# Fewer embedding fields served by the on-chip one-hot lookup, with the remaining fields gathered and transposed

A Trainium2 kernel in raw Bass, reviewed for correctness before it was run.

## The reference

~~~python
import numpy as np
import jax
import jax.numpy as jnp
def _softmax(x, axis=-1):
    return jax.nn.softmax(x, axis=axis)
def _gelu(x):
    return jax.nn.gelu(x, approximate=True)
def _silu(x):
    return jax.nn.silu(x)
def _sigmoid(x):
    return jax.nn.sigmoid(x)
def _layernorm(x, axis=-1, eps=1e-05):
    m = jnp.mean(x, axis=axis, keepdims=True)
    v = jnp.var(x, axis=axis, keepdims=True)
    return (x - m) / jnp.sqrt(v + eps)
def _scatter_add(tgt, idx, src, axis=0):
    return tgt.at[idx].add(src)
def _segment_sum(src, seg, n):
    return jax.ops.segment_sum(src, seg, n)
kernel_name = 'mk_dlrm_tower_d1_rec_r8_80108f'
def setup_inputs(seed: int=0):
    np.random.seed(seed)
    _w = jnp.asarray
    def _rec_inputs():
        import jax
        import jax.numpy as jnp
        _tk = jax.random.key(seed)
        ids = jnp.stack([jax.random.randint(jax.random.fold_in(_tk, 200 + f), (2048,), 0, v, jnp.int32) for f, v in enumerate([1250, 125000, 1000, 1000, 12500, 1000, 12500, 1000, 1250, 1000, 1250, 1250, 1250, 1000, 1250, 1250, 1250, 1000, 1000, 1000, 12500, 1000, 1000, 1250, 1250, 12500])], axis=1)
        tbl_0 = 0.05 * jax.random.normal(jax.random.fold_in(_tk, 500 + 0), (1250, 128), jnp.float32)
        tbl_1 = 0.05 * jax.random.normal(jax.random.fold_in(_tk, 500 + 1), (125000, 128), jnp.float32)
        tbl_2 = 0.05 * jax.random.normal(jax.random.fold_in(_tk, 500 + 2), (1000, 128), jnp.float32)
        tbl_3 = 0.05 * jax.random.normal(jax.random.fold_in(_tk, 500 + 3), (1000, 128), jnp.float32)
        tbl_4 = 0.05 * jax.random.normal(jax.random.fold_in(_tk, 500 + 4), (12500, 128), jnp.float32)
        tbl_5 = 0.05 * jax.random.normal(jax.random.fold_in(_tk, 500 + 5), (1000, 128), jnp.float32)
        tbl_6 = 0.05 * jax.random.normal(jax.random.fold_in(_tk, 500 + 6), (12500, 128), jnp.float32)
        tbl_7 = 0.05 * jax.random.normal(jax.random.fold_in(_tk, 500 + 7), (1000, 128), jnp.float32)
        tbl_8 = 0.05 * jax.random.normal(jax.random.fold_in(_tk, 500 + 8), (1250, 128), jnp.float32)
        tbl_9 = 0.05 * jax.random.normal(jax.random.fold_in(_tk, 500 + 9), (1000, 128), jnp.float32)
        tbl_10 = 0.05 * jax.random.normal(jax.random.fold_in(_tk, 500 + 10), (1250, 128), jnp.float32)
        tbl_11 = 0.05 * jax.random.normal(jax.random.fold_in(_tk, 500 + 11), (1250, 128), jnp.float32)
        tbl_12 = 0.05 * jax.random.normal(jax.random.fold_in(_tk, 500 + 12), (1250, 128), jnp.float32)
        tbl_13 = 0.05 * jax.random.normal(jax.random.fold_in(_tk, 500 + 13), (1000, 128), jnp.float32)
        tbl_14 = 0.05 * jax.random.normal(jax.random.fold_in(_tk, 500 + 14), (1250, 128), jnp.float32)
        tbl_15 = 0.05 * jax.random.normal(jax.random.fold_in(_tk, 500 + 15), (1250, 128), jnp.float32)
        tbl_16 = 0.05 * jax.random.normal(jax.random.fold_in(_tk, 500 + 16), (1250, 128), jnp.float32)
        tbl_17 = 0.05 * jax.random.normal(jax.random.fold_in(_tk, 500 + 17), (1000, 128), jnp.float32)
        tbl_18 = 0.05 * jax.random.normal(jax.random.fold_in(_tk, 500 + 18), (1000, 128), jnp.float32)
        tbl_19 = 0.05 * jax.random.normal(jax.random.fold_in(_tk, 500 + 19), (1000, 128), jnp.float32)
        tbl_20 = 0.05 * jax.random.normal(jax.random.fold_in(_tk, 500 + 20), (12500, 128), jnp.float32)
        tbl_21 = 0.05 * jax.random.normal(jax.random.fold_in(_tk, 500 + 21), (1000, 128), jnp.float32)
        tbl_22 = 0.05 * jax.random.normal(jax.random.fold_in(_tk, 500 + 22), (1000, 128), jnp.float32)
        tbl_23 = 0.05 * jax.random.normal(jax.random.fold_in(_tk, 500 + 23), (1250, 128), jnp.float32)
        tbl_24 = 0.05 * jax.random.normal(jax.random.fold_in(_tk, 500 + 24), (1250, 128), jnp.float32)
        tbl_25 = 0.05 * jax.random.normal(jax.random.fold_in(_tk, 500 + 25), (12500, 128), jnp.float32)
        _rk = jax.random.fold_in(_tk, 7)
        r_dense_features = -0.000520686 + 1.00062 * jax.random.normal(jax.random.fold_in(_rk, 101), (2048, 128), jnp.float32)
        W_top1 = 0.0405887 * jax.random.normal(jax.random.fold_in(_tk, 801), (607, 512), jnp.float32)
        W_top2 = 0.0441942 * jax.random.normal(jax.random.fold_in(_tk, 802), (512, 256), jnp.float32)
        W_top3 = 0.0625 * jax.random.normal(jax.random.fold_in(_tk, 803), (256, 1), jnp.float32)
        b_top1 = jnp.zeros((512,), jnp.float32)
        b_top2 = jnp.zeros((256,), jnp.float32)
        return (r_dense_features, ids, tbl_0, tbl_1, tbl_2, tbl_3, tbl_4, tbl_5, tbl_6, tbl_7, tbl_8, tbl_9, tbl_10, tbl_11, tbl_12, tbl_13, tbl_14, tbl_15, tbl_16, tbl_17, tbl_18, tbl_19, tbl_20, tbl_21, tbl_22, tbl_23, tbl_24, tbl_25, W_top1, b_top1, W_top2, b_top2, W_top3)
    r_dense_features, ids, tbl_0, tbl_1, tbl_2, tbl_3, tbl_4, tbl_5, tbl_6, tbl_7, tbl_8, tbl_9, tbl_10, tbl_11, tbl_12, tbl_13, tbl_14, tbl_15, tbl_16, tbl_17, tbl_18, tbl_19, tbl_20, tbl_21, tbl_22, tbl_23, tbl_24, tbl_25, W_top1, b_top1, W_top2, b_top2, W_top3 = _rec_inputs()
    def _L0_rec_setup():
        import jax, jax.numpy as jnp
        import numpy as np
        B, F, D = (2048, 26, 128)
        key = jax.random.key(seed)
        k1, k2 = jax.random.split(key)
        dense_features = jax.random.normal(k1, (B, D), dtype=jnp.float32)
        sparse_values = jax.random.normal(k2, (B, F, D), dtype=jnp.float32)
        return {'dense_features': dense_features, 'sparse_values': sparse_values}
    _L0_rec_all = _L0_rec_setup()
    _L0_rec_in = {k: v for k, v in _L0_rec_all.items() if k in ()}
    del _L0_rec_all
    return {'r_dense_features': r_dense_features, 'ids': ids, 'tbl_0': tbl_0, 'tbl_1': tbl_1, 'tbl_2': tbl_2, 'tbl_3': tbl_3, 'tbl_4': tbl_4, 'tbl_5': tbl_5, 'tbl_6': tbl_6, 'tbl_7': tbl_7, 'tbl_8': tbl_8, 'tbl_9': tbl_9, 'tbl_10': tbl_10, 'tbl_11': tbl_11, 'tbl_12': tbl_12, 'tbl_13': tbl_13, 'tbl_14': tbl_14, 'tbl_15': tbl_15, 'tbl_16': tbl_16, 'tbl_17': tbl_17, 'tbl_18': tbl_18, 'tbl_19': tbl_19, 'tbl_20': tbl_20, 'tbl_21': tbl_21, 'tbl_22': tbl_22, 'tbl_23': tbl_23, 'tbl_24': tbl_24, 'tbl_25': tbl_25, 'W_top1': W_top1, 'b_top1': b_top1, 'W_top2': W_top2, 'b_top2': b_top2, 'W_top3': W_top3}
def reference(r_dense_features, ids, tbl_0, tbl_1, tbl_2, tbl_3, tbl_4, tbl_5, tbl_6, tbl_7, tbl_8, tbl_9, tbl_10, tbl_11, tbl_12, tbl_13, tbl_14, tbl_15, tbl_16, tbl_17, tbl_18, tbl_19, tbl_20, tbl_21, tbl_22, tbl_23, tbl_24, tbl_25, W_top1, b_top1, W_top2, b_top2, W_top3):
    import jax
    import jax.numpy as jnp
    def _L0_rec_ref(dense_features, sparse_values):
        import jax, jax.numpy as jnp
        import numpy as np
        B, F, D = (2048, 26, 128)
        sd = jnp.einsum('bfd,bd->bf', sparse_values, dense_features)
        ss = jnp.einsum('bfd,bgd->bfg', sparse_values, sparse_values)
        iu, ju = jnp.triu_indices(F, k=1)
        pairs = ss[:, iu, ju]
        return jnp.concatenate([dense_features, sd, pairs], axis=1)
    e = jnp.stack([tbl_0[ids[:, 0]], tbl_1[ids[:, 1]], tbl_2[ids[:, 2]], tbl_3[ids[:, 3]], tbl_4[ids[:, 4]], tbl_5[ids[:, 5]], tbl_6[ids[:, 6]], tbl_7[ids[:, 7]], tbl_8[ids[:, 8]], tbl_9[ids[:, 9]], tbl_10[ids[:, 10]], tbl_11[ids[:, 11]], tbl_12[ids[:, 12]], tbl_13[ids[:, 13]], tbl_14[ids[:, 14]], tbl_15[ids[:, 15]], tbl_16[ids[:, 16]], tbl_17[ids[:, 17]], tbl_18[ids[:, 18]], tbl_19[ids[:, 19]], tbl_20[ids[:, 20]], tbl_21[ids[:, 21]], tbl_22[ids[:, 22]], tbl_23[ids[:, 23]], tbl_24[ids[:, 24]], tbl_25[ids[:, 25]]], axis=1)
    z = _L0_rec_ref(r_dense_features, e)
    z = z.reshape(z.shape[0], -1)
    h = jnp.concatenate([z, r_dense_features], axis=1)
    h = jnp.maximum(h @ W_top1 + b_top1, 0.0)
    h = jnp.maximum(h @ W_top2 + b_top2, 0.0)
    y = h @ W_top3
    return y
_drawn_inputs = setup_inputs
def setup_inputs(seed=0):
    import zlib
    import numpy as np
    out = dict(_drawn_inputs(seed))
    spreads = {'b_top1': (0.0, 0.1), 'b_top2': (0.0, 0.1)}
    factors = {}
    for name, (base, spread) in spreads.items():
        noise = np.random.default_rng([zlib.crc32(name.encode()), seed]).standard_normal(out[name].shape)
        drawn = base * np.exp(spread * noise) if base else spread * noise
        out[name] = jnp.asarray(drawn.astype(out[name].dtype))
    for name, factor in factors.items():
        out[name] = (out[name] * factor).astype(out[name].dtype)
    return out
~~~

## The kernel before

This version passed the check below.

~~~python
from contextlib import ExitStack
import concourse.bass as bass
from concourse import mybir
P = 128
Q = 32
F32 = mybir.dt.float32
F32R = mybir.dt.float32r
I32 = mybir.dt.int32
ACT = mybir.ActivationFunctionType
ALU = mybir.AluOpType
PICKED = (2, 3, 17)
def runs(fields):
    out = []
    for at, f in enumerate(fields):
        if out and out[-1][1] + out[-1][2] == f:
            out[-1][2] += 1
        else:
            out.append([at, f, 1])
    return out
def part(n, places, i):
    return range(n * i // places, n * (i + 1) // places)
def dlrm_tower(nc, dense, ids, ids_t, tables, w_top1, b_top1, w_top2, b_top2, w_top3, out):
    B, D = dense.shape
    F = len(tables)
    NF = F + 1
    H1, H2 = w_top1.shape[1], w_top2.shape[1]
    U = 4
    BS = U * P
    BLOCKS = B // BS
    NG = 4
    NCOL = 28
    CH = NCOL // 4
    UG = 8
    UNITS = P // (NG * UG)
    N1, N2 = H1 // P, H2 // P
    turned = [f for f in range(NF) if f not in PICKED]
    TG = 4
    TGROUPS = -(-len(turned) // TG)
    NT = TGROUPS * U // 2
    NP = len(PICKED)
    V = tables[PICKED[0]].shape[0]
    VC = 8
    VP = V // VC
    RING = 4
    LOOKS = NP * VC
    TILE_LOOKS = 1
    TILE_PLACES = 2 + UNITS
    LAYER_LOOKS = LOOKS - U * TILE_LOOKS
    L1_PLACES = 3
    LAYER_PLACES = 1 + N1 * L1_PLACES + 1 + N1 + 1
    assert all(tables[f].shape[0] == V for f in PICKED) and V == VC * VP and VP <= P and VC % RING == 0
    assert D == P and F < NCOL <= Q and B == BLOCKS * BS and TGROUPS * U % 2 == 0 and BLOCKS > 1
    with ExitStack() as ctx:
        def sb(name, shape, dt=F32):
            return ctx.enter_context(nc.sbuf_tensor(name, shape, dt))
        def psum(name, shape):
            return ctx.enter_context(nc.psum_tensor(name, shape, F32))
        def sem(name):
            return ctx.enter_context(nc.semaphore(name))
        ident = sb("ident", [P, P])
        ids_sb = sb("ids_sb", [P, B // P, F], I32)
        ids_now = sb("ids_now", [P, U, F], I32)
        rows = sb("rows", [P, U, len(turned), D])
        xt = sb("xt", [P, P, Q])
        looked = sb("looked", [P, 2, NP, BS])
        raw = sb("raw", [VP, 2, VC, D])
        tbl_hi = sb("tbl_hi", [VP, 2, VC, D], F32R)
        tbl_lo = sb("tbl_lo", [VP, 2, VC, D], F32R)
        ids_row = sb("ids_row", [P, 2, BS], I32)
        onehot = sb("onehot", [VP, RING, BS], F32R)
        row_no = sb("row_no", [P, VC])
        feat = sb("feat", [P, CH, P])
        feat_hi = sb("feat_hi", [P, CH, BS], F32R)
        feat_lo = sb("feat_lo", [P, CH, BS], F32R)
        x_hi = sb("x_hi", [P, BS], F32R)
        x_lo = sb("x_lo", [P, BS], F32R)
        w1_hi = sb("w1_hi", [P, CH, H1], F32R)
        w1_lo = sb("w1_lo", [P, CH, H1], F32R)
        w1x_hi = sb("w1x_hi", [P, H1], F32R)
        w1x_lo = sb("w1x_lo", [P, H1], F32R)
        w2 = sb("w2", [P, N1, H2])
        w3 = sb("w3", [P, N2])
        b1 = sb("b1", [P, N1])
        b2 = sb("b2", [P, N2])
        h1 = sb("h1", [P, N1, BS])
        h2 = sb("h2", [P, N2, BS])
        y = sb("y", [1, BS])
        late = U - 2
        assert 2 * len(turned) * D >= (CH + 2) * H1
        w1_raw = rows[:, late:U].rearrange("p u f d -> p (u f d)")[:, 0:(CH + 2) * H1]\
            .rearrange("p (c n) -> p c n", n=H1)
        ps_t = [psum(f"ps_t{i}", [P, TG * P]) for i in range(2)]
        ps_g = [psum(f"ps_g{i}", [P, UG, P]) for i in range(2)]
        ps_m, ps_l = psum("ps_m", [P, BS]), psum("ps_l", [P, BS])
        ident_zero, ident_ready = sem("ident_zero"), sem("ident_ready")
        row_no_ready = sem("row_no_ready")
        pads_ready = sem("pads_ready")
        w1_zero, w1_loaded, wx_loaded = sem("w1_zero"), sem("w1_loaded"), sem("wx_loaded")
        wx_summed, w1_hi_ready, w1_lo_ready = sem("wx_summed"), sem("w1_hi_ready"), sem("w1_lo_ready")
        wr_loaded = sem("wr_loaded")
        ids_loaded, ids_copied = sem("ids_loaded"), sem("ids_copied")
        tiles_begun = sem("tiles_begun")
        dense_loaded = [sem(f"dense_loaded{u}") for u in range(U)]
        gathered = [sem(f"gathered{u}") for u in range(U)]
        slot_free = sem("slot_free")
        raw_loaded = [sem(f"raw_loaded{i}") for i in range(2)]
        hi_ready, lo_ready = sem("hi_ready"), sem("lo_ready")
        onehot_ready = sem("onehot_ready")
        onehot_begun = sem("onehot_begun")
        l_ready, l_free = sem("l_ready"), sem("l_free")
        m_ready, m_free = sem("m_ready"), sem("m_free")
        filled = sem("filled")
        t_ready = [sem(f"t_ready{i}") for i in range(2)]
        t_free = [sem(f"t_free{i}") for i in range(2)]
        g_ready = sem("g_ready")
        g_free = [sem(f"g_free{i}") for i in range(2)]
        f_hi_ready, f_lo_ready = sem("f_hi_ready"), sem("f_lo_ready")
        y_stored = sem("y_stored")
        block = ctx.enter_context(nc.Block())
        def pair_row(a, b):
            return D + F + a * (F - 1) - a * (a - 1) // 2 + b - a - 1
        def before(k):
            return 2 if k >= 2 else k + NP - max(x for x in range(NP) if x % 2 == k % 2)
        def turns_done(i, s, u):
            return NT * s + len(range(i, TGROUPS * (u + 1), 2)) + 1
        def tile_looks(u, i):
            return [u * TILE_LOOKS + x for x in part(TILE_LOOKS, TILE_PLACES, i)]
        def layer_looks(i):
            return [U * TILE_LOOKS + x for x in part(LAYER_LOOKS, LAYER_PLACES, i)]
        @block.gpsimd
        def _(pool):
            pool.wait_ge(ident_zero, 1)
            nc.gpsimd.affine_select(out=ident[:, :], in_=ident[:, :], compare_op=ALU.not_equal, fill=1.0,
                                    base=0, pattern=[[-1, P]], channel_multiplier=1).then_inc(ident_ready, 1)
            nc.gpsimd.iota(row_no[:, :], pattern=[[1, VC]], base=0, channel_multiplier=VC,
                           allow_small_or_imprecise_dtypes=True).then_inc(row_no_ready, 1)
            pool.wait_ge(ids_loaded, 16)
            with pool.Fori(0, BLOCKS) as s:
                for u in range(U):
                    pool.wait_ge(slot_free, U * s + u + 1)
                    nc.gpsimd.tensor_copy(ids_now[:, u, :], ids_sb[:, U * s + u, :]).then_inc(ids_copied, 1)
                    pool.wait_ge(ids_copied, U * s + u + 1)
                    pool.sem_inc(tiles_begun, 1)
                    for at, f in enumerate(turned[:-1]):
                        pool.indirect_dma_start(
                            rows[:, u, at, :], None, tables[f],
                            bass.IndirectOffsetOnAxis(ids_now[:, u, f:f + 1], 0)).then_inc(gathered[u], 16)
        @block.sync
        def _(sp):
            def load_lookup(blk, k, first=False):
                b, f = k % 2, PICKED[k]
                if not (first and k < 2):
                    sp.wait_ge(onehot_ready, VC * (NP * blk + k - before(k) + 1))
                src = tables[f].rearrange("(p c) d -> p c d", c=VC)
                most = VP // 16 * 16
                sp.dma_start(raw[0:most, b], src[0:most]).then_inc(raw_loaded[b], 16)
                sp.dma_start(raw[most:VP, b], src[most:VP]).then_inc(raw_loaded[b], 16)
                sp.dma_start(ids_row[:, b, :], ids_t[f:f + 1, bass.ds(blk * BS, BS)].broadcast_to([P, BS]))\
                    .then_inc(raw_loaded[b], 16)
            sp.dma_start(ids_sb[:, :, :], ids.rearrange("(t p) f -> p t f", p=P)).then_inc(ids_loaded, 16)
            for k in range(NP):
                load_lookup(0, k, first=True)
            with sp.Fori(0, BLOCKS - 1) as s:
                for k in range(NP):
                    load_lookup(s + 1, k)
            sp.wait_ge(y_stored, 16 * (BLOCKS + 1))
        def move_transposed(eng, copy, parity, s, u, groups):
            for k in groups:
                m = TGROUPS * u + k
                if m % 2 != parity:
                    continue
                group = turned[TG * k:TG * k + TG]
                eng.wait_ge(t_ready[parity], NT * s + m // 2 + 1)
                for at, f, n in runs(group):
                    last = copy(xt[:, :, f:f + n],
                                ps_t[parity][:, at * P:(at + n) * P].rearrange("p (f b) -> p b f", f=n))
                last.then_inc(t_free[parity], 1)
        def move_gram(eng, copy, mine, quads, s, u, v):
            eng.wait_ge(g_ready, UNITS * (U * s + u) + v + 1)
            for q in quads:
                for j in range(4):
                    src = ps_g[v % 2][Q * q:Q * q + Q, :, q * NCOL:(q + 1) * NCOL]\
                        .rearrange("p i (c j) -> p j i c", j=4)[:, j]
                    b = v * NG * UG + q
                    dst = feat[Q * j:Q * j + Q, :, b:b + NG * (UG - 1) + 1:NG].rearrange("p c i -> p i c")
                    last = copy(dst, src)
            last.then_inc(g_free[mine], 1)
        @block.vector
        def _(dve):
            def move_looked(blk, k):
                dve.wait_ge(l_ready, NP * blk + k + 1)
                nc.vector.tensor_copy(looked[:, blk % 2, k, :], ps_l[:, :]).then_inc(l_free, 1)
            def make_onehots(blk, chunks):
                for x in chunks:
                    k, c = divmod(x, VC)
                    b = k % 2
                    if c == 0:
                        dve.wait_ge(hi_ready, NP * blk + k + 1)
                        nc.vector.tensor_tensor(tbl_lo[:, b], raw[:, b], tbl_hi[:, b].bitcast(F32),
                                                ALU.subtract).then_inc(lo_ready, 1)
                    dve.wait_ge(onehot_begun, LOOKS * blk + x + 1)
                    nc.vector.tensor_tensor(onehot[:, c % RING, :], ids_row[0:VP, b, :],
                                            row_no[0:VP, c:c + 1].broadcast_to([VP, BS]),
                                            ALU.is_equal).then_inc(onehot_ready, 1)
                    if c == 0 and k > 0:
                        move_looked(blk, k - 1)
            def block_steps(s, look):
                def split_feat(u):
                    dve.wait_ge(f_hi_ready, U * s + u + 1)
                    nc.vector.tensor_tensor(feat_lo[:, :, u * P:(u + 1) * P], feat[:, :, :],
                                            feat_hi[:, :, u * P:(u + 1) * P].bitcast(F32),
                                            ALU.subtract).then_inc(f_lo_ready, 1)
                for u in range(U):
                    move_transposed(dve, nc.vector.tensor_copy, 0, s, u, range(2))
                    if look:
                        make_onehots(s + 1, tile_looks(u, 0))
                    move_transposed(dve, nc.vector.tensor_copy, 0, s, u, range(2, 4))
                    if look:
                        make_onehots(s + 1, tile_looks(u, 1))
                    move_transposed(dve, nc.vector.tensor_copy, 0, s, u, range(4, TGROUPS))
                    if u > 0:
                        split_feat(u - 1)
                    dve.wait_ge(t_free[1], turns_done(1, s, u))
                    bs = slice(u * P, (u + 1) * P)
                    nc.vector.tensor_tensor(x_lo[:, bs], xt[:, :, F], x_hi[:, bs].bitcast(F32), ALU.subtract)
                    for v in range(UNITS):
                        if look:
                            make_onehots(s + 1, tile_looks(u, 2 + v))
                        if u > 0 and v == 0:
                            dve.wait_ge(f_lo_ready, U * s + u)
                        move_gram(dve, nc.vector.tensor_copy, 0, (0, 1), s, u, v)
                if look:
                    make_onehots(s + 1, layer_looks(0))
                split_feat(U - 1)
                if look:
                    for i in range(1, LAYER_PLACES):
                        make_onehots(s + 1, layer_looks(i))
                    move_looked(s + 1, NP - 1)
                else:
                    for k, (dst, bias) in enumerate([(h1[:, 1], b1[:, 1:2]), (h1[:, 3], b1[:, 3:4]),
                                                     (h2[:, 1], b2[:, 1:2])]):
                        dve.wait_ge(l_ready, NP * BLOCKS + k + 1)
                        nc.vector.tensor_scalar(dst, ps_l[:, :], bias, 0.0, ALU.add, ALU.max)\
                            .then_inc(l_free, 1)
            nc.vector.memset(ident[:, :], 0.0).then_inc(ident_zero, 1)
            dve.sem_inc(slot_free, late)
            dve.sem_inc(t_free[0], 1)
            dve.sem_inc(g_free[0], 2)
            dve.sem_inc(l_free, 1)
            dve.sem_inc(onehot_begun, RING - 1)
            nc.vector.memset(w1_raw[:, 0:CH, :], 0.0).then_inc(w1_zero, 1)
            nc.vector.memset(xt[:, :, NF:Q], 0.0).then_inc(pads_ready, 1)
            dve.wait_ge(row_no_ready, 1)
            make_onehots(0, range(LOOKS // 2))
            dve.wait_ge(wx_loaded, 32)
            nc.vector.tensor_tensor(w1_raw[:, CH, :], w1_raw[:, CH, :], w1_raw[:, CH + 1, :], ALU.add)\
                .then_inc(wx_summed, 1)
            dve.wait_ge(w1_hi_ready, 2)
            nc.vector.tensor_tensor(w1_lo[:, :, :], w1_raw[:, 0:CH, :], w1_hi[:, :, :].bitcast(F32),
                                    ALU.subtract).then_inc(w1_lo_ready, 1)
            nc.vector.tensor_tensor(w1x_lo[:, :], w1_raw[:, CH, :], w1x_hi[:, :].bitcast(F32), ALU.subtract)\
                .then_inc(w1_lo_ready, 1)
            dve.wait_ge(w1_lo_ready, 2)
            dve.sem_inc(slot_free, U - late)
            make_onehots(0, range(LOOKS // 2, LOOKS))
            move_looked(0, NP - 1)
            dve.wait_ge(wr_loaded, 16 * (N1 + N2 + N2 + 1))
            with dve.Fori(0, BLOCKS - 1) as s:
                block_steps(s, True)
            block_steps(BLOCKS - 1, False)
        @block.scalar
        def _(act):
            def split_table(blk, k, first=False):
                b = k % 2
                act.wait_ge(raw_loaded[b], 48 * (len(range(b, NP, 2)) * blk + k // 2 + 1))
                if not (first and k < 2):
                    act.wait_ge(l_ready, NP * blk + k - before(k) + 1)
                nc.scalar.copy(tbl_hi[:, b], raw[:, b]).then_inc(hi_ready, 1)
            def split_tables(blk, chunks, first=False):
                for x in chunks:
                    if x % VC == VC // 2 and x // VC + 1 < NP:
                        split_table(blk, x // VC + 1, first)
            def load_dense(s, u):
                act.dma_start(rows[:, u, len(turned) - 1, :], dense[bass.ds(s * BS + u * P, P), :])\
                    .then_inc(dense_loaded[u], 16)
            def block_steps(s, look):
                def split_feat(u):
                    for i in range(2):
                        act.wait_ge(g_free[i], UNITS * (U * s + u + 1) + 2)
                    nc.scalar.copy(feat_hi[:, :, u * P:(u + 1) * P], feat[:, :, :]).then_inc(f_hi_ready, 1)
                if look:
                    split_table(s + 1, 0)
                for u in range(U):
                    bs = slice(u * P, (u + 1) * P)
                    for i in range(2):
                        if look:
                            split_tables(s + 1, tile_looks(u, i))
                    move_transposed(act, nc.scalar.copy, 1, s, u, range(2))
                    if u > 0:
                        split_feat(u - 1)
                    move_transposed(act, nc.scalar.copy, 1, s, u, range(2, TGROUPS - 2))
                    act.wait_ge(l_free, NP * (s + 1) + 1)
                    for at, f, n in runs(PICKED):
                        last = nc.scalar.copy(xt[:, :, f:f + n],
                                              looked[:, s % 2, at:at + n, bs].rearrange("p f b -> p b f"))
                    last.then_inc(filled, 1)
                    m = TGROUPS * (u + 1) - 1
                    at = len(turned) - 1 - TG * (TGROUPS - 1)
                    act.wait_ge(t_ready[m % 2], NT * s + m // 2 + 1)
                    nc.scalar.copy(x_hi[:, bs], ps_t[m % 2][:, at * P:(at + 1) * P])
                    move_transposed(act, nc.scalar.copy, 1, s, u, range(TGROUPS - 2, TGROUPS))
                    for v in range(UNITS):
                        if look:
                            split_tables(s + 1, tile_looks(u, 2 + v))
                        if v == 0:
                            if u > 0:
                                act.wait_ge(f_lo_ready, U * s + u)
                        move_gram(act, nc.scalar.copy, 1, (2, 3), s, u, v)
                    if look:
                        load_dense(s + 1, u)
                split_feat(U - 1)
                outs = [(h1[:, n], b1[:, n:n + 1]) for n in range(N1)] + [(h2[:, n], b2[:, n:n + 1])
                                                                        for n in range(N2)]
                done = (N1 + N2 + 1) * s
                place = 0
                if look:
                    split_tables(s + 1, layer_looks(0))
                    place = 1
                for k, (dst, bias) in enumerate(outs):
                    if not look and k % 2:
                        continue
                    if look:
                        n = L1_PLACES if k < N1 else N1 // N2
                        if k == N1:
                            n += 1
                        for i in range(n):
                            split_tables(s + 1, layer_looks(place + i))
                        place += n
                    done = done + 1
                    act.wait_ge(m_ready, done)
                    nc.scalar.activation(dst, ps_m[:, :], ACT.Relu, bias=bias).then_inc(m_free, 1)
                if look:
                    split_tables(s + 1, layer_looks(place))
                    assert place + 1 == LAYER_PLACES
                act.wait_ge(m_ready, done + 1)
                act.wait_ge(y_stored, 16 * (s + 1))
                nc.scalar.copy(y[:, :], ps_m[0:1, :]).then_inc(m_free, 1)
                act.wait_ge(m_free, done + 2)
                act.dma_start(out[bass.ds(s * BS, BS), :].rearrange("b o -> o b"), y[:, :]).then_inc(y_stored, 16)
            act.sem_inc(t_free[1], 1)
            act.sem_inc(g_free[1], 2)
            act.sem_inc(m_free, 1)
            act.sem_inc(y_stored, 16)
            for u in range(late):
                load_dense(0, u)
            split_table(0, 0, first=True)
            act.dma_start(w1_raw[:, CH, :], w_top1[0:D, :]).then_inc(wx_loaded, 16)
            act.dma_start(w1_raw[:, CH + 1, :], w_top1[w_top1.shape[0] - D:, :]).then_inc(wx_loaded, 16)
            act.wait_ge(w1_zero, 1)
            for a in range(F - 1):
                c, j = a // 4, a % 4
                act.dma_start(w1_raw[Q * j + a + 1:Q * j + F, c, :],
                              w_top1[pair_row(a, a + 1):pair_row(a, F - 1) + 1, :]).then_inc(w1_loaded, 16)
            for j in range(4):
                n = len(range(j, F, 4))
                act.dma_start(w1_raw[Q * j + F:Q * j + F + 1, 0:n, :],
                              w_top1[D + j:D + F:4, :].unsqueeze(0)).then_inc(w1_loaded, 16)
            act.dma_start(w2[:, :, :], w_top2.rearrange("(k p) n -> p k n", p=P)).then_inc(wr_loaded, 16)
            for k in range(N2):
                act.dma_start(w3[:, k:k + 1], w_top3[k * P:(k + 1) * P, :]).then_inc(wr_loaded, 16)
            for k in range(N1):
                act.dma_start(b1[:, k:k + 1], b_top1[k * P:(k + 1) * P].unsqueeze(1)).then_inc(wr_loaded, 16)
            for k in range(N2):
                act.dma_start(b2[:, k:k + 1], b_top2[k * P:(k + 1) * P].unsqueeze(1)).then_inc(wr_loaded, 16)
            split_tables(0, range(LOOKS // 2), first=True)
            act.wait_ge(w1_loaded, 16 * (F - 1 + 4))
            nc.scalar.copy(w1_hi[:, :, :], w1_raw[:, 0:CH, :]).then_inc(w1_hi_ready, 1)
            act.wait_ge(wx_summed, 1)
            nc.scalar.copy(w1x_hi[:, :], w1_raw[:, CH, :]).then_inc(w1_hi_ready, 1)
            split_tables(0, range(LOOKS // 2, LOOKS), first=True)
            act.wait_ge(w1_lo_ready, 2)
            for u in range(late, U):
                load_dense(0, u)
            act.wait_ge(wr_loaded, 16 * (N1 + N2 + N2 + 1))
            with act.Fori(0, BLOCKS - 1) as s:
                block_steps(s, True)
            block_steps(BLOCKS - 1, False)
        @block.tensor
        def _(pe):
            def look_up(blk, chunks):
                for x in chunks:
                    k, c = divmod(x, VC)
                    b = k % 2
                    if c == 0:
                        pe.wait_ge(l_free, NP * blk + k + 1)
                        pe.wait_ge(lo_ready, NP * blk + k + 1)
                    pe.wait_ge(onehot_ready, LOOKS * blk + x + 1)
                    nc.tensor.matmul(ps_l[:, :], tbl_hi[:, b, c, :], onehot[:, c % RING, :],
                                     start=(c == 0), stop=False).then_inc(onehot_begun, 1)
                    last = nc.tensor.matmul(ps_l[:, :], tbl_lo[:, b, c, :], onehot[:, c % RING, :],
                                            start=False, stop=(c == VC - 1))
                    if c == VC - 1:
                        last.then_inc(l_ready, 1)
            def block_steps(s, look):
                for u in range(U):
                    pe.wait_ge(dense_loaded[u], 16 * (s + 1))
                    pe.wait_ge(gathered[u], 16 * (len(turned) - 1) * (s + 1))
                    for k in range(TGROUPS):
                        m = TGROUPS * u + k
                        pe.wait_ge(t_free[m % 2], NT * s + m // 2 + 1)
                        for i in range(min(TG, len(turned) - TG * k)):
                            last = nc.tensor.transpose(ps_t[m % 2][:, i * P:(i + 1) * P],
                                                       rows[:, u, TG * k + i, :], ident[:, :])
                        last.then_inc(t_ready[m % 2], 1)
                        if look and k == TGROUPS // 2 - 1:
                            look_up(s + 1, tile_looks(u, 0))
                    if look:
                        look_up(s + 1, tile_looks(u, 1))
                    for i in range(2):
                        pe.wait_ge(t_free[i], turns_done(i, s, u))
                    pe.wait_ge(filled, U * s + u + 1)
                    for v in range(UNITS):
                        for i in range(2):
                            pe.wait_ge(g_free[i], UNITS * (U * s + u) + v + 1)
                        for i in range(UG):
                            b = (v * UG + i) * NG
                            last = nc.tensor.matmul(ps_g[v % 2][:, i, 0:NG * NCOL], xt[:, b:b + NG, :],
                                                    xt[:, b:b + NG, 0:NCOL], start=True, stop=True)
                            if v == 0 and i == 0:
                                last.then_inc(slot_free, 1)
                        last.then_inc(g_ready, 1)
                        if look:
                            look_up(s + 1, tile_looks(u, 2 + v))
                place = 0
                count = [0, 0]
                def layer_place():
                    nonlocal place
                    if look:
                        look_up(s + 1, layer_looks(place))
                    place += 1
                def bank(k):
                    if look or k % 2 == 0:
                        pe.wait_ge(m_free, (N1 + N2 + 1) * s + count[0] + 1)
                        count[0] += 1
                        return ps_m, m_ready
                    pe.wait_ge(l_free, NP * BLOCKS + count[1] + 1)
                    count[1] += 1
                    return ps_l, l_ready
                def results_read():
                    pe.wait_ge(m_free, (N1 + N2 + 1) * s + count[0] + 1)
                    if not look:
                        pe.wait_ge(l_free, NP * BLOCKS + count[1] + 1)
                layer_place()
                pe.wait_ge(f_hi_ready, U * (s + 1))
                for n in range(N1):
                    ps, ready = bank(n)
                    ns = slice(n * P, (n + 1) * P)
                    passes = [(w1x_hi[:, ns], x_hi[:, :]), (w1x_lo[:, ns], x_hi[:, :]), (w1x_hi[:, ns], x_lo[:, :])]
                    for c in range(CH):
                        passes += [(w1_hi[:, c, ns], feat_hi[:, c, :]), (w1_lo[:, c, ns], feat_hi[:, c, :])]
                    first_lo = len(passes)
                    passes += [(w1_hi[:, c, ns], feat_lo[:, c, :]) for c in range(CH)]
                    for i, (w, a) in enumerate(passes):
                        if n == 0 and i == first_lo:
                            pe.wait_ge(f_lo_ready, U * (s + 1))
                        last = nc.tensor.matmul(ps[:, :], w, a, start=(i == 0), stop=(i == len(passes) - 1))
                        if i == len(passes) - 1:
                            last.then_inc(ready, 1)
                        if (i + 1) % (len(passes) // L1_PLACES) == 0:
                            layer_place()
                layer_place()
                results_read()
                for n in range(N2):
                    ps, ready = bank(N1 + n)
                    for k in range(N1):
                        last = nc.tensor.matmul(ps[:, :], w2[:, k, n * P:(n + 1) * P], h1[:, k, :],
                                                start=(k == 0), stop=(k == N1 - 1))
                        if k == N1 - 1:
                            last.then_inc(ready, 1)
                        if k % N2 == N2 - 1:
                            layer_place()
                for _ in range(LAYER_PLACES - place):
                    layer_place()
                results_read()
                ps, ready = bank(N1 + N2)
                for k in range(N2):
                    last = nc.tensor.matmul(ps[0:1, :], w3[:, k:k + 1], h2[:, k, :],
                                            start=(k == 0), stop=(k == N2 - 1))
                last.then_inc(ready, 1)
            look_up(0, range(LOOKS))
            pe.wait_ge(ident_ready, 1)
            pe.wait_ge(pads_ready, 1)
            pe.wait_ge(w1_lo_ready, 2)
            pe.wait_ge(wr_loaded, 16 * (N1 + N2 + N2 + 1))
            with pe.Fori(0, BLOCKS - 1) as s:
                block_steps(s, True)
            block_steps(BLOCKS - 1, False)
_TABLES = 26
_INS = (["r_dense_features", "ids"] + [f"tbl_{f}" for f in range(_TABLES)]
        + ["W_top1", "b_top1", "W_top2", "b_top2", "W_top3"])
def kernel(**inputs):
    import numpy as np
    import concourse.bacc as bacc
    from concourse.bass_utils import run_bass_kernel_spmd
    nc = bacc.Bacc("TRN2", target_bir_lowering=False, num_devices=1)
    given = {name: np.ascontiguousarray(inputs[name]) for name in _INS}
    given["ids_t"] = np.ascontiguousarray(given["ids"].T)
    arrays, ap = {}, {}
    for name, a in given.items():
        arrays[f"in_{name}"] = a
        ap[name] = nc.dram_tensor(f"in_{name}", a.shape, mybir.dt.from_np(a.dtype), kind="ExternalInput").ap()
    out = nc.dram_tensor("out_y", (given["ids"].shape[0], 1), F32, kind="ExternalOutput").ap()
    dlrm_tower(nc, ap["r_dense_features"], ap["ids"], ap["ids_t"], [ap[f"tbl_{f}"] for f in range(_TABLES)],
               ap["W_top1"], ap["b_top1"], ap["W_top2"], ap["b_top2"], ap["W_top3"], out)
    r = run_bass_kernel_spmd(nc, [arrays], core_ids=[0])
    return r.results[0]["out_y"]
~~~

## The change

The kernel fetches a few small tables by a one-hot matmul against table chunks and gathers every other field with an indirect DMA followed by a TensorE transpose. This version takes field 17 out of the lookup set and sends it through the gather path. That leaves two lookups per block, with 16 chunks instead of 24, and 25 transposed columns instead of 24. All counts, places and buffer sizes are meant to follow from `PICKED`.

~~~diff
--- before.py
+++ after.py
@@ -7,9 +7,9 @@
 F32R = mybir.dt.float32r
 I32 = mybir.dt.int32
 ACT = mybir.ActivationFunctionType
 ALU = mybir.AluOpType
-PICKED = (2, 3, 17)
+PICKED = (2, 3)
 def runs(fields):
     out = []
     for at, f in enumerate(fields):
         if out and out[-1][1] + out[-1][2] == f:
~~~

## The check

The check is the build for the chip, then a run in the instruction-level simulator with its race detector on. The run must end, and the outputs must be finite and agree with the reference within bounds. The ways it can end:

A. it passes
B. a data race: two accesses to the same memory (SBUF, PSUM or DRAM) that nothing orders, a PSUM bank conflict among them
C. a semaphore race: a wait that different increments can meet, or an increment or clear that is not ordered with a wait and can change what the wait sees
D. deadlock or hang: instructions wait on each other for ever, whether the build finds the cycle, the simulator stops, or the run times out
E. NaN or inf turns up in an output or on the way
F. wrong values: finite, but they differ from the reference by more than the check allows
G. a read of memory that was never written or still holds another tile's data, or an access out of bounds
H. the build refuses the kernel: no space, an operand or instruction that the hardware rules do not allow, or a check of the builder such as low-precision accumulation
I. the chip stops the program with an error

## The review, before the run

**Derived numbers.** `NP` goes from 3 to 2, `LOOKS` from 24 to 16 and `LAYER_LOOKS` from 20 to 12. `len(turned)` goes from 24 to 25, so `TGROUPS` goes from 6 to 7 and `NT` from 12 to 14. The assertions hold: 7·4 is even and 2·25·128 = 6400 ≥ 9·512. `rows` grows by 2 KiB per partition and `looked` shrinks by 4 KiB, so space is fine.

**Lookup pipeline, safe.**
- `before(k)` gives 2 for both k, which is the distance to the previous user of slot `k % 2`.
- `raw_loaded[b]` gets 48 per load and is waited at 48·(blk+1).
- `load_lookup` waits for `onehot_ready` ≥ 8·(2·blk+k−1), the end of the previous user of that slot.
- `split_table` for k=1 falls on chunk 4 (layer place 1). DVE needs it at chunk 8 (place 7), where PE waits for `l_free`, which follows `move_looked` of k=0.
- PE, ACT and DVE all walk 19 layer places. No cycle appears.
- The final block's `NP * BLOCKS` offsets on `l_free` and `l_ready` match two moves per block.

**Gathers, safe.** There are 24 per tile against `16 * (len(turned) - 1) * (s + 1)`. Field 26 (dense) stays last in `turned`, and `at` becomes 0 for a one-member group.

**Transpose banks, the least trusted place.** Group `m = TGROUPS * u + k` uses `ps_t[m % 2]`. DVE moves parity 0 and ACT moves parity 1. With six groups, the dense group m = 6u+5 was always odd, so ACT both split it into `x_hi` and moved it into `xt`. With seven, m = 7u+6 is 6, 13, 20, 27, so its parity now alternates. For u=0 and u=2 the dense group lies in `ps_t[0]` and DVE moves it.

The totals still balance: 14 groups per parity, and `turns_done(0,s,0)` = 14s+5 and `turns_done(1,s,0)` = 14s+4 are reachable. ACT waits for m=6 before moving m=5. PE needs only m=4 freed (by DVE) to issue m=6, so there is no deadlock.

The ordering does not survive, in two ways:

1. `nc.scalar.copy(x_hi[:, bs], ps_t[m % 2][:, at * P:(at + 1) * P])` on ACT and the DVE copy in `move_transposed(..., range(4, TGROUPS))` both start on `t_ready[0]`. They read the same bank on all four quadrants, and neither waits for the other. The Trainium skill's PSUM page says two engines in one bank and quadrant collide even when both only read. The gram evacuation avoids this by giving DVE and ACT different quadrants.

2. For even u, `nc.vector.tensor_tensor(x_lo[:, bs], xt[:, :, F], ...)` reads a column that DVE itself has just written. At u=0 the only wait between is `dve.wait_ge(t_free[1], turns_done(1, s, u))`. That semaphore counts ACT's moves; at u=0 it is met by m=1, 3, 5 and says nothing of m=6. The DVE copy raises `t_free[0]`, which DVE never waits on. The Trainium skill's VectorE page says a same-engine read after write is not safe without a semaphore. At u=0 no DVE instruction stands between the write and the read. Elsewhere the kernel does wait on its own engine, for example ACT on `g_free[1]` before `split_feat`.

**Neighbouring hazards, closed.**
- `x_hi` still precedes ACT's m=5 or m=19 move, so `t_free[1]` covers DVE's read of `x_hi`.
- PE waits on both `turns_done` values before the grams, so it cannot overwrite `ps_t[0]` under ACT's read.
- ACT's write of `xt[:, :, F]` at u=1 follows `g_free[0]`, which DVE raises after its `x_lo` read.
- `rows` reuse follows `slot_free`. The `w1_raw` alias is still released by `w1_lo_ready`.

**Numerics and reads.** Field 17 is now gathered as plain fp32. Only column group 0 of the last bank is read, so no stale PSUM columns are used. In execution order the values would be right, so the race detector is what should stop this run. It should do so in the first block, at tile 0.

Chances: A 5%, B 88%, C 1%, D 2%, E 0.5%, F 1.5%, G 1%, H 0.5%, I 0.5%.

Forecast: B.

## The result

The version failed with a data race.

~~~text
PsumBankConflict: PSUM bank conflict (core 0): Activation READ(ps_t0) and the earlier DVE READ(ps_t0) both use PSUM bank 0, partitions 0-31, and nothing orders them: the earlier instruction is DVE instruction #31 and engine Activation is only synchronized with DVE instructions through #30. Two engines may not access one 2048-byte PSUM bank within the same 32-partition quadrant at the same time, reads included and whether or not their bytes overlap (here partitions 0-127 on DVE and 0-127 on Activation): the bank is one single-ported RAM per partition and the hardware does not arbitrate. On trn2 the NEFF runs to completion and NRT reports TRAINIUM_NC_ERROR_TYPE_PSUM_COLLISION (NRT_EXEC_COMPLETED_WITH_ERR, code 1004), a colliding read can return corrupted data and a colliding Activation or DVE write is mostly dropped; measured for every pairing of a PE write, an Activation read or write and a DVE read or write in one block, clean across quadrants and across banks. Order the two with a semaphore wait, or put them on different banks. (neuron-cc's scheduler fences such pairs, in a pass concourse does not run; Tile serializes the accesses to each PSUM bank.)
Prior Instruction I-530 : DVE TensorCopy wait:S[t_ready0]>=R[DVE_tmp_527] out=[dt.float32@xt_set+26:[[4096, 128], [32, 128]]] in=[dt.float32@ps_t0_set:[[512, 128], [1, 128]]]  update:S[t_free0]++1
Current Instruction I-1188 : ACT TensorCopy wait:S[t_ready0]>=R[Activation_tmp_1185] out=[dt.float32r@x_hi_set:[[512, 128], [1, 128]]] in=[dt.float32@ps_t0_set:[[512, 128], [1, 128]]] 
~~~

## The repair

A later version passed the same check. Against the failing version:

~~~diff
--- before.py
+++ after.py
@@ -8,7 +8,7 @@
 I32 = mybir.dt.int32
 ACT = mybir.ActivationFunctionType
 ALU = mybir.AluOpType
-PICKED = (2, 3)
+PICKED = (2, 3, 17, 18)
 def runs(fields):
     out = []
     for at, f in enumerate(fields):
@@ -43,7 +43,7 @@
     VP = V // VC
     RING = 4
     LOOKS = NP * VC
-    TILE_LOOKS = 1
+    TILE_LOOKS = 3
     TILE_PLACES = 2 + UNITS
     LAYER_LOOKS = LOOKS - U * TILE_LOOKS
     L1_PLACES = 3
@@ -158,7 +158,27 @@
                 sp.dma_start(ids_row[:, b, :], ids_t[f:f + 1, bass.ds(blk * BS, BS)].broadcast_to([P, BS]))\
                     .then_inc(raw_loaded[b], 16)
             sp.dma_start(ids_sb[:, :, :], ids.rearrange("(t p) f -> p t f", p=P)).then_inc(ids_loaded, 16)
-            for k in range(NP):
+            for k in range(2):
+                load_lookup(0, k, first=True)
+            sp.dma_start(w1_raw[:, CH, :], w_top1[0:D, :]).then_inc(wx_loaded, 16)
+            sp.dma_start(w1_raw[:, CH + 1, :], w_top1[w_top1.shape[0] - D:, :]).then_inc(wx_loaded, 16)
+            sp.wait_ge(w1_zero, 1)
+            for a in range(F - 1):
+                c, j = a // 4, a % 4
+                sp.dma_start(w1_raw[Q * j + a + 1:Q * j + F, c, :],
+                              w_top1[pair_row(a, a + 1):pair_row(a, F - 1) + 1, :]).then_inc(w1_loaded, 16)
+            for j in range(4):
+                n = len(range(j, F, 4))
+                sp.dma_start(w1_raw[Q * j + F:Q * j + F + 1, 0:n, :],
+                              w_top1[D + j:D + F:4, :].unsqueeze(0)).then_inc(w1_loaded, 16)
+            sp.dma_start(w2[:, :, :], w_top2.rearrange("(k p) n -> p k n", p=P)).then_inc(wr_loaded, 16)
+            for k in range(N2):
+                sp.dma_start(w3[:, k:k + 1], w_top3[k * P:(k + 1) * P, :]).then_inc(wr_loaded, 16)
+            for k in range(N1):
+                sp.dma_start(b1[:, k:k + 1], b_top1[k * P:(k + 1) * P].unsqueeze(1)).then_inc(wr_loaded, 16)
+            for k in range(N2):
+                sp.dma_start(b2[:, k:k + 1], b_top2[k * P:(k + 1) * P].unsqueeze(1)).then_inc(wr_loaded, 16)
+            for k in range(2, NP):
                 load_lookup(0, k, first=True)
             with sp.Fori(0, BLOCKS - 1) as s:
                 for k in range(NP):
@@ -251,7 +271,7 @@
             nc.vector.memset(w1_raw[:, 0:CH, :], 0.0).then_inc(w1_zero, 1)
             nc.vector.memset(xt[:, :, NF:Q], 0.0).then_inc(pads_ready, 1)
             dve.wait_ge(row_no_ready, 1)
-            make_onehots(0, range(LOOKS // 2))
+            make_onehots(0, range(LOOKS))
             dve.wait_ge(wx_loaded, 32)
             nc.vector.tensor_tensor(w1_raw[:, CH, :], w1_raw[:, CH, :], w1_raw[:, CH + 1, :], ALU.add)\
                 .then_inc(wx_summed, 1)
@@ -260,10 +280,9 @@
                                     ALU.subtract).then_inc(w1_lo_ready, 1)
             nc.vector.tensor_tensor(w1x_lo[:, :], w1_raw[:, CH, :], w1x_hi[:, :].bitcast(F32), ALU.subtract)\
                 .then_inc(w1_lo_ready, 1)
+            move_looked(0, NP - 1)
             dve.wait_ge(w1_lo_ready, 2)
             dve.sem_inc(slot_free, U - late)
-            make_onehots(0, range(LOOKS // 2, LOOKS))
-            move_looked(0, NP - 1)
             dve.wait_ge(wr_loaded, 16 * (N1 + N2 + N2 + 1))
             with dve.Fori(0, BLOCKS - 1) as s:
                 block_steps(s, True)
@@ -354,30 +373,11 @@
             for u in range(late):
                 load_dense(0, u)
             split_table(0, 0, first=True)
-            act.dma_start(w1_raw[:, CH, :], w_top1[0:D, :]).then_inc(wx_loaded, 16)
-            act.dma_start(w1_raw[:, CH + 1, :], w_top1[w_top1.shape[0] - D:, :]).then_inc(wx_loaded, 16)
-            act.wait_ge(w1_zero, 1)
-            for a in range(F - 1):
-                c, j = a // 4, a % 4
-                act.dma_start(w1_raw[Q * j + a + 1:Q * j + F, c, :],
-                              w_top1[pair_row(a, a + 1):pair_row(a, F - 1) + 1, :]).then_inc(w1_loaded, 16)
-            for j in range(4):
-                n = len(range(j, F, 4))
-                act.dma_start(w1_raw[Q * j + F:Q * j + F + 1, 0:n, :],
-                              w_top1[D + j:D + F:4, :].unsqueeze(0)).then_inc(w1_loaded, 16)
-            act.dma_start(w2[:, :, :], w_top2.rearrange("(k p) n -> p k n", p=P)).then_inc(wr_loaded, 16)
-            for k in range(N2):
-                act.dma_start(w3[:, k:k + 1], w_top3[k * P:(k + 1) * P, :]).then_inc(wr_loaded, 16)
-            for k in range(N1):
-                act.dma_start(b1[:, k:k + 1], b_top1[k * P:(k + 1) * P].unsqueeze(1)).then_inc(wr_loaded, 16)
-            for k in range(N2):
-                act.dma_start(b2[:, k:k + 1], b_top2[k * P:(k + 1) * P].unsqueeze(1)).then_inc(wr_loaded, 16)
-            split_tables(0, range(LOOKS // 2), first=True)
+            split_tables(0, range(LOOKS), first=True)
             act.wait_ge(w1_loaded, 16 * (F - 1 + 4))
             nc.scalar.copy(w1_hi[:, :, :], w1_raw[:, 0:CH, :]).then_inc(w1_hi_ready, 1)
             act.wait_ge(wx_summed, 1)
             nc.scalar.copy(w1x_hi[:, :], w1_raw[:, CH, :]).then_inc(w1_hi_ready, 1)
-            split_tables(0, range(LOOKS // 2, LOOKS), first=True)
             act.wait_ge(w1_lo_ready, 2)
             for u in range(late, U):
                 load_dense(0, u)
~~~

## Which parts matter

Each of these was run through the same check:

- only the part of the repair at lines 11 to 11 (from `PICKED = (2, 3)`) of the failing version: passed the check
- only the part of the repair at lines 46 to 46 (from `TILE_LOOKS = 1`) of the failing version: failed with a data race, as before
- only the part of the repair at lines 161 to 161 (from `for k in range(NP):`) of the failing version: failed with a data race ("RaceCondition: Single-core race (core 0) / WRITE(rows) without proper synchronization with prior op WRITE(rows) that updates wx_loaded to 16, but this WRITE only waited on wx_loaded >= 0. Both are SDMA packets (numbered per (queue, engine) ring, over the whole run, in the order their producers registered them): prior is packets on HWDGE queue of SP (qSPDynamicHW) engines 0,1,2,3,4,5,6,7,8,9,10,11,12,13,14,15 (#7 on engine 0); current is packets on HWDGE queue of Activation (qActDynamicHW) engines 0,1,2,3,4,5,6,7,8,9,10,11,12,13,14,15 (#2 on engine 0): di")
- only the part of the repair at lines 254 to 254 (from `make_onehots(0, range(LOOKS // 2))`) of the failing version: failed with a data race ("RaceCondition: Single-core race (core 0) / READ(raw) without proper synchronization with prior op WRITE(raw) that updates raw_loaded1 to 64, but this READ only waited on raw_loaded1 >= 48. The prior op is SDMA packets on HWDGE queue of SP (qSPDynamicHW) engines 0,1,2,3,4,5,6,7,8,9,10,11,12,13,14,15 (#10 on engine 0). / Prior Instruction I-438 :  SP DMACopy wait:S[onehot_ready]>=R[SP_tmp_435] out=[dt.float32@raw_set+1024:[[2048, 112], [1, 1024]]] in=[dt.float32@in_tbl_3_set:[[1024, 112], [1, 1024]]] queue=qSPDynamicHW mode=Copy oob_is_err=True cce_op=AluO")
- only the part of the repair at lines 263 to 266 (from `dve.wait_ge(w1_lo_ready, 2)`) of the failing version: deadlocked ("DeadlockException: Deadlock detected! / simulate(): machine quiescent with 7 timeline(s) still parked — deadlock: /   core 0 I-1148: parked on SemWait { wait: SyncWait { sync_type: semaphore, id: 135, ant_name: Some("t_ready1"), wait_mode: sem_ge_reg, wait_value: None, wait_reg: Some("Activation_tmp_1145") }, receive_overhead_ns: 8 }")
- only the part of the repair at lines 357 to 380 (from `act.dma_start(w1_raw[:, CH, :], w_top1[0:D, :]).then_inc(wx_loaded, 16`) of the failing version: deadlocked ("DeadlockException: Deadlock detected! / simulate(): machine quiescent with 10 timeline(s) still parked — deadlock: /   core 0 I-1097: parked on SemWait { wait: SyncWait { sync_type: semaphore, id: 105, ant_name: Some("w1_loaded"), wait_mode: sem_ge_imm, wait_value: Some(464), wait_reg: None }, receive_overhead_ns: 8 }")

## Why

**Fault.** `PICKED = (2, 3)` leaves 25 entries in `turned`, so `TGROUPS` rises from 6 to 7. The dense field is last in `turned`, so its transpose group is `m = TGROUPS * u + TGROUPS - 1`. With 6 that was 5, 11, 17, 23, always odd. With 7 it is 6, 13, 20, 27.

`move_transposed` gives even `m` to DVE and odd `m` to ACT. ACT reads the dense group once more, whatever its parity:

`nc.scalar.copy(x_hi[:, bs], ps_t[m % 2][:, at * P:(at + 1) * P])`

While `m` was odd, ACT made both reads in its own queue. For u = 0 and u = 2 the group now lies in `ps_t[0]`, DVE moves it, and ACT reads the same bank on all 128 partitions.

**How the message arises.** The DVE output is `xt_set+26` and one field wide, which is the one-member dense group. Leaving out waits and semaphore increments, the DVE instructions are:
- #1–3: the memsets.
- #4–12: the first half of the one-hots.
- #13–15: the W_top1 sum and splits.
- #16–25: the second half of the one-hots, with one `move_looked`.
- #26: the last `move_looked`.
- #27–28: group 0, in two runs of fields.
- #29 and #30: groups 2 and 4.
- #31: group 6.

No lookup chunk falls between these moves, because the single one sits at place 5 of the tile. So #31 is tile 0 of the first block.

PE may transpose group 6 once `t_free[0]` reaches 4, which is the initial 1 plus the moves of groups 0, 2 and 4. ACT's copy itself waits only on `t_ready[0]`, and its earlier waits reach no later DVE instruction, so through PE it knows DVE up to #30. DVE's move of group 6 waits on the same `t_ready[0]`, and neither engine waits for the other.

The assertion `TGROUPS * U % 2 == 0` does not guard this: with `U = 4` it is always true.

**Repair.** The line `PICKED = (2, 3, 17, 18)` passed alone. It leaves 23 entries, so `TGROUPS` is 6 again, the dense group is `6u + 5` and `at` is 2. ACT is then the only reader of that group on every tile. That is a real cure of the ordering, though it gives up the smaller lookup set. The odd-count trap remains in the code; `assert TGROUPS % 2 == 0` would expose it (not run).

The other parts have nothing to do with the fault.
- `TILE_LOOKS = 3` alone fails as before.
- The rest moves the weight loads from ACT to SP and regroups the prologue's lookups. Its pieces break when applied singly:
  - the loads added on SP are then issued twice, and race on `rows`;
  - the loads removed from ACT leave `w1_loaded` short of 464;
  - the one-hot piece alone races on `raw`;
  - the `move_looked` piece alone deadlocks.

**Not settled.** The run stopped at the first conflict. For even u, `x_lo` also reads `xt[:, :, F]` after DVE's own write of that column, and no wait of DVE between them covers that write; no run shows whether the checker would report that. A version that keeps `(2, 3)` and orders the two readers was not run.

## On a chip

Yes, if the two reads overlap in time: the Trainium skill's PSUM page reports that a VectorE and a ScalarE read of one bank and quadrant raise `PSUM_COLLISION` (status 1004) and mostly return wrong data. Both reads are released by the same `t_ready[0]` value, but ACT has other work before its read, so nothing shown settles how often they would overlap. At u = 0, where no DVE instruction stands between write and read, the unguarded DVE read of `xt[:, :, F]` could also be stale, as the review says; at u = 2 the `split_feat` subtraction stands between, and one intervening DVE instruction removed the staleness where it was measured.

## The review in hindsight

The review was right in both letter and cause. The deciding step was to work out the dense group's index with the new group count: "With seven, m = 7u+6 is 6, 13, 20, 27, so its parity now alternates." It then asked which engine moves an even group and which engine reads it again for `x_hi`, and found that both "start on `t_ready[0]`" with no wait between them. That is the pair in the tool's message, and its "tile 0" agrees with the count of DVE instructions up to #31.

It also noted that PE needs only group 4 freed before group 6, which is why the tool says ACT is synchronised through #30. It did not take balanced totals of 14 groups per parity as proof of order. Its second hazard, the `x_lo` read behind `t_free[1]`, follows from the code but is neither confirmed nor refuted by any run.

## What to carry to other kernels

When a change alters how many groups rotate over two banks, recompute the bank and the owning engine of every group that has a second reader, on every trip. Totals that balance per bank do not show that two readers are ordered. Two engines reading one PSUM bank and quadrant need a wait between them even though neither writes. Check too that an assertion on a product, such as `TGROUPS * U % 2 == 0`, really constrains the factor the code relies on.
